# A change to a kernel

A Trainium2 kernel in Tile for eight cores. Each change is traced through the code before it is run; then its result is given, and at the end why.

## The inputs

From the reference program:

~~~python
kernel_name = 'mk_prb_d1_jaxref_r4_77c99b'
~~~

The reference program's inputs, by name, type and shape, before any split over the cores:

~~~text
L0_attn_x: bfloat16 [8, 512, 256]
L0_attn_Wqkv: bfloat16 [256, 768]
L0_attn_bqkv: bfloat16 [768]
L0_attn_Wout: bfloat16 [256, 256]
L0_attn_bout: bfloat16 [256]
L0_ffn_router_w: bfloat16 [256, 8]
L0_ffn_router_b: bfloat16 [8]
L0_ffn_w1: bfloat16 [8, 256, 1024]
L0_ffn_b1: bfloat16 [8, 1024]
L0_ffn_w2: bfloat16 [8, 1024, 256]
L0_ffn_b2: bfloat16 [8, 256]
~~~

## The kernel

This version passes the check below.

~~~python
import numpy as np
import concourse.bass as bass
import concourse.tile as tile
from concourse import mybir
from concourse.libnrt import (
    PhysicalAddress,
    get_dma_mask_from_physical,
    logical_to_physical_core_id,
)
from concourse.kernels.custom_comms.operand import DstId, remote_transfer
F32 = mybir.dt.float32
BF = mybir.dt.bfloat16
U32 = mybir.dt.uint32
AF = mybir.ActivationFunctionType
OP = mybir.AluOpType
AX = mybir.AxisListType
NE = 8
def input_shard_spec():
    return {"L0_attn_x": (("core_a", "core_b", "hbm"), None, None)}
def kernel(tc, ins, outs):
    nc = tc.nc
    x = ins["L0_attn_x"]
    wqkv, bqkv = ins["L0_attn_Wqkv"], ins["L0_attn_bqkv"]
    wout, bout = ins["L0_attn_Wout"], ins["L0_attn_bout"]
    rw, rb = ins["L0_ffn_router_w"], ins["L0_ffn_router_b"]
    w1, b1, w2, b2 = ins["L0_ffn_w1"], ins["L0_ffn_b1"], ins["L0_ffn_w2"], ins["L0_ffn_b2"]
    out = outs[0]
    p = np.arange(128)
    c64 = np.arange(64)
    maskLR = np.stack([c64[None, :] >= (p % 64)[:, None], c64[None, :] <= (p % 64)[:, None]], 1)
    hm = np.stack([(p % 32) // 16 == 0, (p % 32) // 16 == 1], 1)
    ones32 = (np.arange(32)[None, :] // 16) == (p // 64)[:, None]
    ident = np.eye(128)
    cf = np.concatenate(
        [maskLR.reshape(128, 128), hm, ones32, ident, np.tile(np.arange(8), (128, 1))], 1
    ).astype(np.float32)
    NCF = cf.shape[1]
    cf_d = nc.inline_tensor(cf)
    with tc.sbuf_pool(name="sb", bufs=1) as sb, tc.psum_pool(name="ps", bufs=1) as psp, tc.sbuf_pool(
        name="wk", bufs=2
    ) as wk, tc.sbuf_pool(name="wt", bufs=3) as wt:
        xt = sb.tile([128, 4, 256], BF, name="xt")
        nc.sync.dma_start(out=xt[:], in_=x[0].rearrange("(t p) d -> p t d", p=128))
        cft = sb.tile([128, NCF], F32, name="cft")
        nc.scalar.dma_start(out=cft[:], in_=cf_d[:])
        wq_s = sb.tile([128, 2, 768], BF, name="wq_s")
        nc.scalar.dma_start(out=wq_s[:], in_=wqkv[:, :].rearrange("(k p) n -> p k n", p=128))
        rw_s = sb.tile([128, 2, 8], BF, name="rw_s")
        nc.sync.dma_start(out=rw_s[:], in_=rw[:, :].rearrange("(k p) n -> p k n", p=128))
        bqk_s = sb.tile([128, 4], BF, name="bqk_s")
        nc.sync.dma_start(out=bqk_s[:], in_=bqkv[0:512].rearrange("(k p) -> p k", p=128))
        bvb_s = sb.tile([128, 256], BF, name="bvb_s")
        nc.sync.dma_start(out=bvb_s[:], in_=bqkv[512:768].unsqueeze(0).broadcast_to([128, 256]))
        rbb_s = sb.tile([128, 8], BF, name="rbb_s")
        nc.sync.dma_start(out=rbb_s[:], in_=rb[:].unsqueeze(0).broadcast_to([128, 8]))
        wo_s = sb.tile([128, 2, 256], BF, name="wo_s")
        nc.sync.dma_start(out=wo_s[:], in_=wout[:, :].rearrange("(k p) n -> p k n", p=128))
        b29 = sb.tile([9, 256], BF, name="b29")
        nc.sync.dma_start(out=b29[0:8, :], in_=b2[:, :])
        nc.sync.dma_start(out=b29[8:9, :], in_=bout[:].unsqueeze(0))
        b1r = sb.tile([64, 128], BF, name="b1r")
        nc.sync.dma_start(out=b1r[:], in_=b1[:, :].rearrange("e (c p) -> (e c) p", p=128))
        identb = sb.tile([128, 128], BF, name="identb")
        mlr = sb.tile([128, 2, 64], BF, name="mlr")
        on32 = sb.tile([128, 32], BF, name="on32")
        nc.vector.tensor_copy(mlr[:].rearrange("p a b -> p (a b)"), cft[:, 0:128])
        hmf = cft[:, 128:130]
        nc.vector.tensor_copy(on32[:], cft[:, 130:162])
        nc.vector.tensor_copy(identb[:], cft[:, 162:290])
        iota8 = cft[:, 290:298]
        bqkf = sb.tile([128, 4], F32, name="bqkf")
        nc.vector.tensor_copy(bqkf[:], bqk_s[:])
        kbm = sb.tile([128, 2, 2], F32, name="kbm")
        for m in range(2):
            nc.vector.tensor_scalar(kbm[:, m, :], hmf, bqkf[:, 2 + m : 3 + m], None, OP.mult)
        xn = sb.tile([128, 4, 256], BF, name="xn")
        st = sb.tile([128, 4, 6], F32, name="st")
        mv = sb.tile([128, 4, 2], F32, name="mv")
        rstd = sb.tile([128, 4], F32, name="rstd")
        epst = sb.tile([128, 1], F32, name="epst")
        nc.vector.memset(epst[:], 1e-5)
        for t in range(4):
            nc.vector.bn_stats(st[:, t, :], xt[:, t, :])
            nc.vector.bn_aggr(mv[:, t, :], st[:, t, :])
        nc.scalar.activation(rstd[:], mv[:, :, 1], AF.Ln, bias=epst[:])
        nc.scalar.activation(rstd[:], rstd[:], AF.Exp, scale=-0.5)
        for t in range(4):
            nc.vector.tensor_scalar(xn[:, t, :], xt[:, t, :], mv[:, t, 0:1], rstd[:, t : t + 1], OP.subtract, OP.mult)
        xnT = sb.tile([128, 2, 512], BF, name="xnT")
        for k in range(2):
            pt = psp.tile([128, 512], BF, name="pt", tag="a", bufs=2)
            for t in range(4):
                nc.tensor.transpose(pt[:, t * 128 : (t + 1) * 128], xn[:, t, k * 128 : (k + 1) * 128], identb[:])
            nc.vector.tensor_copy(xnT[:, k, :], pt[:])
        pl = psp.tile([128, 4, 8], F32, name="pl", tag="a", bufs=2)
        for t in range(4):
            for k in range(2):
                nc.tensor.matmul(pl[:, t, :], xnT[:, k, t * 128 : (t + 1) * 128], rw_s[:, k, :], start=(k == 0), stop=(k == 1))
        lg = sb.tile([128, 4, 8], F32, name="lg")
        nc.vector.tensor_tensor(lg[:], pl[:], rbb_s[:].unsqueeze(1).broadcast_to([128, 4, 8]), OP.add)
        mx = sb.tile([128, 4, 8], F32, name="mx")
        mi = sb.tile([128, 4, 8], U32, name="mi")
        for t in range(4):
            nc.vector.max(mx[:, t, :], lg[:, t, :])
            nc.vector.max_index(mi[:, t, :], mx[:, t, :], lg[:, t, :])
        mif = sb.tile([128, 4, 2], F32, name="mif")
        nc.vector.tensor_copy(mif[:], mi[:, :, 0:2])
        gd = sb.tile([128, 4], F32, name="gd")
        nc.vector.tensor_tensor(gd[:], mx[:, :, 1], mx[:, :, 0], OP.subtract)
        gt = sb.tile([128, 4], F32, name="gt")
        nc.scalar.activation(gt[:], gd[:], AF.Exp)
        g1 = sb.tile([128, 4, 2], F32, name="g1")
        gs = sb.tile([128, 4], F32, name="gs")
        nc.vector.tensor_scalar(gs[:], gt[:], 1.0, None, OP.add)
        nc.vector.reciprocal(g1[:, :, 0], gs[:])
        nc.vector.tensor_tensor(g1[:, :, 1], gt[:], g1[:, :, 0], OP.mult)
        oh = sb.tile([128, 4, 2, 8], F32, name="oh")
        for k in range(2):
            nc.vector.tensor_tensor(
                oh[:, :, k, :],
                iota8.unsqueeze(1).broadcast_to([128, 4, 8]),
                mif[:, :, k].unsqueeze(2).broadcast_to([128, 4, 8]),
                OP.is_equal,
            )
        G = sb.tile([128, 4, 9], F32, name="G")
        tmpg = sb.tile([128, 4, 8], F32, name="tmpg")
        nc.vector.tensor_tensor(tmpg[:], oh[:, :, 0, :], g1[:, :, 0].unsqueeze(2).broadcast_to([128, 4, 8]), OP.mult)
        nc.vector.tensor_tensor(G[:, :, 0:8], oh[:, :, 1, :], g1[:, :, 1].unsqueeze(2).broadcast_to([128, 4, 8]), OP.mult)
        nc.vector.tensor_tensor(G[:, :, 0:8], G[:, :, 0:8], tmpg[:], OP.add)
        nc.vector.memset(G[:, :, 8:9], 1.0)
        Gb = sb.tile([128, 4, 9], BF, name="Gb")
        nc.vector.tensor_copy(Gb[:], G[:])
        pg = psp.tile([9, 512], BF, name="pg", tag="a", bufs=2)
        for t in range(4):
            nc.tensor.transpose(pg[:, t * 128 : (t + 1) * 128], Gb[:, t, :], identb[:])
        GT = sb.tile([9, 512], BF, name="GT")
        nc.vector.tensor_copy(GT[:], pg[:])
        pb1 = psp.tile([128, 64], BF, name="pb1", tag="a", bufs=2)
        nc.tensor.transpose(pb1[:], b1r[:], identb[0:64, 0:64])
        b1T = sb.tile([128, 64], F32, name="b1T")
        nc.vector.tensor_copy(b1T[:], pb1[:])
        qT = sb.tile([128, 2, 512], BF, name="qT")
        Kbd = sb.tile([128, 2, 8, 2, 64], BF, name="Kbd")
        for m in range(2):
            pq = psp.tile([128, 512], F32, name="pq", tag="a", bufs=2)
            for k in range(2):
                nc.tensor.matmul(pq[:], wq_s[:, k, m * 128 : (m + 1) * 128], xnT[:, k, :], start=(k == 0), stop=(k == 1))
            nc.scalar.activation(qT[:, m, :], pq[:], AF.Identity, bias=bqkf[:, m : m + 1])
            pk = psp.tile([128, 512], F32, name="pk", tag="a", bufs=2)
            for k in range(2):
                nc.tensor.matmul(pk[:], wq_s[:, k, 256 + m * 128 : 256 + (m + 1) * 128], xnT[:, k, :], start=(k == 0), stop=(k == 1))
            for e in range(2):
                nc.vector.tensor_scalar(
                    Kbd[:, m, :, e, :],
                    pk[:].rearrange("p (b c) -> p b c", b=8),
                    hmf[:, e : e + 1],
                    kbm[:, m, e : e + 1],
                    OP.mult,
                    OP.add,
                )
        Vbd = sb.tile([128, 8, 8, 32], BF, name="Vbd")
        nc.gpsimd.memset(Vbd[:], 0.0)
        xnTd = sb.tile([128, 2, 8, 2, 64], BF, name="xnTd")
        for e in range(2):
            nc.gpsimd.tensor_copy(xnTd[:, :, :, e, :], xnT[:].rearrange("p k (b c) -> p k b c", c=64))
        for bb in range(4):
            pv = psp.tile([128, 2, 256], F32, name="pv", tag="a", bufs=2)
            for j in range(2):
                for k in range(2):
                    nc.tensor.matmul(pv[:, j, :], xnTd[:, k, 2 * bb + j, :, :], wq_s[:, k, 512:768], start=(k == 0), stop=(k == 1))
            for e in range(2):
                for j in range(2):
                    ps_ = slice(64 * e, 64 * e + 64)
                    nc.vector.tensor_tensor(
                        Vbd[ps_, 2 * bb + j, :, 16 * e : 16 * e + 16],
                        pv[ps_, j, :].rearrange("p (r e d) -> p r e d", e=2, d=16)[:, :, e, :],
                        bvb_s[ps_, :].rearrange("p (r e d) -> p r e d", e=2, d=16)[:, :, e, :],
                        OP.add,
                    )
        P = sb.tile([128, 2, 8, 4, 192], BF, name="P")
        nc.gpsimd.memset(P[:, :, 0, :, 0:64], 0.0)
        nc.gpsimd.memset(P[:, :, 7, :, 128:192], 0.0)
        aT = sb.tile([128, 2, 512], BF, name="aT")
        def win(kb):
            lo = 64 if kb == 0 else 0
            hi = 128 if kb == 7 else 192
            return lo, hi
        for m in range(2):
            num = psp.tile([128, 512], F32, name="num", tag="num")
            den = psp.tile([128, 512], F32, name="den", tag="den")
            for kc in range(4):
                for rr in range(2):
                    s_ = psp.tile([128, 2, 512], F32, name="s_", tag="s", bufs=2)
                    for r2 in range(2):
                        r = 2 * rr + r2
                        for j in range(2):
                            kb = 2 * kc + j
                            lo, hi = win(kb)
                            q0 = 64 * kb - 64 + lo
                            nc.tensor.matmul(
                                s_[:, r2, j * 192 + lo : j * 192 + hi],
                                Kbd[32 * r : 32 * r + 32, m, kb, :, :],
                                qT[32 * r : 32 * r + 32, m, q0 : q0 + hi - lo],
                                start=True,
                                stop=True,
                            )
                    if kc in (1, 2):
                        nc.scalar.activation(
                            P[:, m, 2 * kc : 2 * kc + 2, 2 * rr : 2 * rr + 2, :].rearrange("p b r c -> p r b c"),
                            s_[:, :, 0:384].rearrange("p r (b c) -> p r b c", b=2),
                            AF.Exp,
                            scale=0.25,
                        )
                    else:
                        for j in range(2):
                            kb = 2 * kc + j
                            lo, hi = win(kb)
                            nc.scalar.activation(
                                P[:, m, kb, 2 * rr : 2 * rr + 2, lo:hi],
                                s_[:, :, j * 192 + lo : j * 192 + hi],
                                AF.Exp,
                                scale=0.25,
                            )
                pm = P[:, m, 2 * kc : 2 * kc + 2, :, :].rearrange("p b r (s c) -> p (b r) s c", c=64)[:, :, 0:3:2, :]
                nc.vector.tensor_tensor(pm, pm, mlr[:].unsqueeze(1).broadcast_to([128, 8, 2, 64]), OP.mult)
                for j in range(2):
                    kb = 2 * kc + j
                    lo, hi = win(kb)
                    q0 = 64 * kb - 64 + lo
                    for dst, wsrc in ((num, None), (den, on32)):
                        for r in range(4):
                            nc.tensor.matmul(
                                dst[32 * r : 32 * r + 32, q0 : q0 + hi - lo],
                                Vbd[:, kb, 4 * m + r, :] if wsrc is None else on32[:],
                                P[:, m, kb, r, lo:hi],
                                start=(kb == 0),
                                stop=(kb == 7),
                                skip_group_check=True,
                                tile_position=(0, 32 * r),
                            )
            rec = wk.tile([128, 512], F32, name="rec")
            nc.vector.reciprocal(rec[:], den[:])
            nc.vector.tensor_tensor(aT[:, m, :], num[:], rec[:], OP.mult)
        acc = sb.tile([128, 4, 256], F32, name="acc")
        for t in range(4):
            po = psp.tile([128, 256], F32, name="po", tag="a", bufs=2)
            ts_ = slice(t * 128, (t + 1) * 128)
            for m in range(2):
                nc.tensor.matmul(po[:], aT[:, m, ts_], wo_s[:, m, :], start=(m == 0), stop=False)
            nc.tensor.matmul(po[:], GT[:, ts_], b29[:], start=False, stop=True)
            nc.vector.tensor_tensor(acc[:, t, :], po[:], xt[:, t, :], OP.add)
        for e in range(NE):
            w1t = wt.tile([128, 2, 1024], BF, name="w1t")
            nc.sync.dma_start(out=w1t[:], in_=w1[e].rearrange("(k p) h -> p k h", p=128))
            w2t = wt.tile([128, 8, 256], BF, name="w2t")
            nc.scalar.dma_start(out=w2t[:], in_=w2[e].rearrange("(c p) d -> p c d", p=128))
            hT = wk.tile([128, 8, 512], BF, name="hT")
            for c in range(8):
                ph = psp.tile([128, 512], F32, name="ph", tag="s", bufs=2)
                for k in range(2):
                    nc.tensor.matmul(ph[:], w1t[:, k, c * 128 : (c + 1) * 128], xnT[:, k, :], start=(k == 0), stop=(k == 1))
                nc.scalar.activation(hT[:, c, :], ph[:], AF.Relu, bias=b1T[:, e * 8 + c : e * 8 + c + 1])
            for t in range(4):
                py = psp.tile([128, 256], F32, name="py", tag="a", bufs=2)
                for c in range(8):
                    nc.tensor.matmul(py[:], hT[:, c, t * 128 : (t + 1) * 128], w2t[:, c, :], start=(c == 0), stop=(c == 7))
                nc.vector.scalar_tensor_tensor(acc[:, t, :], py[:], G[:, t, e : e + 1], acc[:, t, :], OP.mult, OP.add)
        mine = sb.tile([128, 4, 256], BF, name="mine")
        nc.vector.tensor_copy(mine[:], acc[:])
        every = sb.tile([128, 8, 1024], BF, name="every")
        gather_to_rank0(tc, out, every, mine)
def gather_to_rank0(tc, out, every, mine):
    nc = tc.nc
    ov = out[:, :, :].rearrange("r (t p) d -> p r t d", p=128)
    with tc.collective(replica_groups=[list(range(8))], shared_outs=[every[:]], sems=1) as cc:
        (sem,) = cc.sems
        for arm in tc.SwitchCoreId([mybir.EngineType.Pool, mybir.EngineType.SP], n=512):
            rank = arm.logical % 8
            dst = logical_to_physical_core_id((arm.logical - rank) % 128, arm.node_id_4, trn_type="TRN2")
            pa = PhysicalAddress.from_phys(dst)
            mask = get_dma_mask_from_physical(arm.pa.phys, dst)
            if rank != 0:
                cc.remote_dma_fused(
                    [
                        remote_transfer(
                            dst_ids=[DstId(rid=pa.rid, pnc=pa.pnc)],
                            dma_engine_mask=mask,
                            remote_sem=sem.sem,
                            src=mine[:].rearrange("p t d -> p (t d)"),
                            dst=every[:, rank, :],
                        )
                    ]
                )
            else:
                cc.wait_entry_barrier(synchronizes=[every[:]])
                total = 0
                for r in range(1, 8):
                    src = logical_to_physical_core_id((arm.logical + r) % 128, arm.node_id_4, trn_type="TRN2")
                    total += bin(get_dma_mask_from_physical(src, dst)).count("1")
                nc.sync.dma_start(out=ov[:, 0, :, :], in_=mine[:])
                cc.wait_inc(sem, total, acquire=[every[:]])
                nc.sync.dma_start(
                    out=ov[:, 1:8, :, :], in_=every[:, 1:8, :].rearrange("p r (t d) -> p r t d", t=4)
                )
~~~

## The check

Each version is built for the chip and then run in the instruction-level simulator with its race detector on. The run must end, and the outputs must be finite and agree with the reference within bounds. A version can fail by a data race, a semaphore race, a deadlock, NaN or inf, wrong values, a read of memory that it has not written, or a refusal by the build. The simulator fills memory that was never written with NaN and refuses most reads of bytes that still belong to an earlier tile. Tile gives a tile its slot at its first write; tiles of one tag take their slots in the order in which the code first writes them, while other ready work may be reordered; a deadlock over slots is found when the kernel is built.

## Change 1, to the kernel above

~~~diff
--- before.py
+++ after.py
@@ -11,10 +11,14 @@
 F32 = mybir.dt.float32
 BF = mybir.dt.bfloat16
 U32 = mybir.dt.uint32
+I32 = mybir.dt.int32
+F16 = mybir.dt.float16
 AF = mybir.ActivationFunctionType
 OP = mybir.AluOpType
 AX = mybir.AxisListType
+ET = mybir.EngineType
 NE = 8
+W = 256
 def input_shard_spec():
     return {"L0_attn_x": (("core_a", "core_b", "hbm"), None, None)}
 def kernel(tc, ins, outs):
@@ -30,49 +34,57 @@
     maskLR = np.stack([c64[None, :] >= (p % 64)[:, None], c64[None, :] <= (p % 64)[:, None]], 1)
     hm = np.stack([(p % 32) // 16 == 0, (p % 32) // 16 == 1], 1)
     ones32 = (np.arange(32)[None, :] // 16) == (p // 64)[:, None]
-    ident = np.eye(128)
-    cf = np.concatenate(
-        [maskLR.reshape(128, 128), hm, ones32, ident, np.tile(np.arange(8), (128, 1))], 1
-    ).astype(np.float32)
-    NCF = cf.shape[1]
-    cf_d = nc.inline_tensor(cf)
-    with tc.sbuf_pool(name="sb", bufs=1) as sb, tc.psum_pool(name="ps", bufs=1) as psp, tc.sbuf_pool(
-        name="wk", bufs=2
-    ) as wk, tc.sbuf_pool(name="wt", bufs=3) as wt:
+    tok = np.stack([p + 128 * t for t in range(4)], 1)
+    tabs = [
+        ("iota1", np.tile(np.arange(1, 513), (128, 1))),
+        ("iota0", np.tile(np.arange(512), (128, 1))),
+        ("tri", p[:, None] < p[None, :]),
+        ("ones", np.ones((128, 128))),
+        ("ident", np.eye(128)),
+        ("mlr", maskLR.reshape(128, 128)),
+        ("on32", ones32),
+        ("hm", hm),
+        ("iota8", np.tile(np.arange(8), (128, 1))),
+        ("tok", tok),
+    ]
+    off, o = {}, 0
+    for n_, a in tabs:
+        off[n_] = (o, o + a.shape[1])
+        o += a.shape[1]
+    ch_d = nc.inline_tensor(np.concatenate([a.astype(np.float16) for _, a in tabs], 1))
+    with tc.sbuf_pool(name="sb", bufs=1) as sb, tc.psum_pool(name="ps", bufs=1) as psp, tc.sbuf_pool(name="wk", bufs=2) as wk:
         xt = sb.tile([128, 4, 256], BF, name="xt")
-        nc.sync.dma_start(out=xt[:], in_=x[0].rearrange("(t p) d -> p t d", p=128))
-        cft = sb.tile([128, NCF], F32, name="cft")
-        nc.scalar.dma_start(out=cft[:], in_=cf_d[:])
+        nc.sync.dma_start(out=xt[:, 0:2, :], in_=x[0, 0:256].rearrange("(t p) d -> p t d", p=128))
+        nc.scalar.dma_start(out=xt[:, 2:4, :], in_=x[0, 256:512].rearrange("(t p) d -> p t d", p=128))
+        nc.scalar.preload_act_table_set("natural_log_exp_and_others")
         wq_s = sb.tile([128, 2, 768], BF, name="wq_s")
-        nc.scalar.dma_start(out=wq_s[:], in_=wqkv[:, :].rearrange("(k p) n -> p k n", p=128))
+        nc.sync.dma_start(out=wq_s[:], in_=wqkv[:, :].rearrange("(k p) n -> p k n", p=128))
+        cht = sb.tile([128, o], F16, name="cht")
+        nc.sync.dma_start(out=cht[:], in_=ch_d[:])
+        tab = {k: cht[:, a:b] for k, (a, b) in off.items()}
         rw_s = sb.tile([128, 2, 8], BF, name="rw_s")
         nc.sync.dma_start(out=rw_s[:], in_=rw[:, :].rearrange("(k p) n -> p k n", p=128))
-        bqk_s = sb.tile([128, 4], BF, name="bqk_s")
-        nc.sync.dma_start(out=bqk_s[:], in_=bqkv[0:512].rearrange("(k p) -> p k", p=128))
-        bvb_s = sb.tile([128, 256], BF, name="bvb_s")
-        nc.sync.dma_start(out=bvb_s[:], in_=bqkv[512:768].unsqueeze(0).broadcast_to([128, 256]))
         rbb_s = sb.tile([128, 8], BF, name="rbb_s")
         nc.sync.dma_start(out=rbb_s[:], in_=rb[:].unsqueeze(0).broadcast_to([128, 8]))
+        brow = sb.tile([70, 128], BF, name="brow")
+        nc.sync.dma_start(out=brow[0:6, :], in_=bqkv[:].rearrange("(c p) -> c p", p=128))
+        nc.sync.dma_start(out=brow[6:70, :], in_=b1[:, :].rearrange("e (c p) -> (e c) p", p=128))
         wo_s = sb.tile([128, 2, 256], BF, name="wo_s")
         nc.sync.dma_start(out=wo_s[:], in_=wout[:, :].rearrange("(k p) n -> p k n", p=128))
         b29 = sb.tile([9, 256], BF, name="b29")
-        nc.sync.dma_start(out=b29[0:8, :], in_=b2[:, :])
-        nc.sync.dma_start(out=b29[8:9, :], in_=bout[:].unsqueeze(0))
-        b1r = sb.tile([64, 128], BF, name="b1r")
-        nc.sync.dma_start(out=b1r[:], in_=b1[:, :].rearrange("e (c p) -> (e c) p", p=128))
-        identb = sb.tile([128, 128], BF, name="identb")
-        mlr = sb.tile([128, 2, 64], BF, name="mlr")
-        on32 = sb.tile([128, 32], BF, name="on32")
-        nc.vector.tensor_copy(mlr[:].rearrange("p a b -> p (a b)"), cft[:, 0:128])
-        hmf = cft[:, 128:130]
-        nc.vector.tensor_copy(on32[:], cft[:, 130:162])
-        nc.vector.tensor_copy(identb[:], cft[:, 162:290])
-        iota8 = cft[:, 290:298]
-        bqkf = sb.tile([128, 4], F32, name="bqkf")
-        nc.vector.tensor_copy(bqkf[:], bqk_s[:])
-        kbm = sb.tile([128, 2, 2], F32, name="kbm")
-        for m in range(2):
-            nc.vector.tensor_scalar(kbm[:, m, :], hmf, bqkf[:, 2 + m : 3 + m], None, OP.mult)
+        bo_s = sb.tile([1, 256], BF, name="bo_s")
+        nc.sync.dma_start(out=b29[1:9, :], in_=b2[:, :])
+        nc.sync.dma_start(out=bo_s[:], in_=bout[:].unsqueeze(0))
+        w1t = sb.tile([128, NE, 2, 1024], BF, name="w1t")
+        w2t = sb.tile([128, NE, 8, 256], BF, name="w2t")
+        for e in range(NE):
+            nc.sync.dma_start(out=w1t[:, e], in_=w1[e].rearrange("(k p) h -> p k h", p=128))
+            nc.sync.dma_start(out=w2t[:, e], in_=w2[e].rearrange("(c p) d -> p c d", p=128))
+        wz = sb.tile([128, 512], BF, name="wz")
+        nc.vector.memset(wz[:], 0.0)
+        pw = psp.tile([128, 512], F32, name="pw", tag="a", bufs=2)
+        for _ in range(11):
+            nc.tensor.matmul(pw[:], wz[:, 0:128], wz[:], start=True, stop=True)
         xn = sb.tile([128, 4, 256], BF, name="xn")
         st = sb.tile([128, 4, 6], F32, name="st")
         mv = sb.tile([128, 4, 2], F32, name="mv")
@@ -82,20 +94,42 @@
         for t in range(4):
             nc.vector.bn_stats(st[:, t, :], xt[:, t, :])
             nc.vector.bn_aggr(mv[:, t, :], st[:, t, :])
-        nc.scalar.activation(rstd[:], mv[:, :, 1], AF.Ln, bias=epst[:])
-        nc.scalar.activation(rstd[:], rstd[:], AF.Exp, scale=-0.5)
+            if t % 2:
+                u = slice(t - 1, t + 1)
+                nc.scalar.activation(rstd[:, u], mv[:, u, 1], AF.Ln, bias=epst[:])
+                nc.scalar.activation(rstd[:, u], rstd[:, u], AF.Exp, scale=-0.5)
         for t in range(4):
             nc.vector.tensor_scalar(xn[:, t, :], xt[:, t, :], mv[:, t, 0:1], rstd[:, t : t + 1], OP.subtract, OP.mult)
+        identb = sb.tile([128, 128], BF, name="identb")
+        nc.scalar.copy(identb[:], tab["ident"])
+        mlr = sb.tile([128, 2, 64], BF, name="mlr")
+        nc.gpsimd.tensor_copy(mlr[:].rearrange("p a b -> p (a b)"), tab["mlr"])
+        on32 = sb.tile([128, 32], BF, name="on32")
+        nc.gpsimd.tensor_copy(on32[:], tab["on32"])
+        hmf = sb.tile([128, 2], F32, name="hmf")
+        nc.gpsimd.tensor_copy(hmf[:], tab["hm"])
+        Vbd = sb.tile([128, 8, 8, 32], BF, name="Vbd")
+        nc.gpsimd.memset(Vbd[:], 0.0)
+        P = sb.tile([128, 2, 4, 8, 192], BF, name="P")
+        nc.gpsimd.memset(P[:, :, :, 0, 0:64], 0.0)
+        nc.gpsimd.memset(P[:, :, :, 7, 128:192], 0.0)
         xnT = sb.tile([128, 2, 512], BF, name="xnT")
         for k in range(2):
             pt = psp.tile([128, 512], BF, name="pt", tag="a", bufs=2)
             for t in range(4):
                 nc.tensor.transpose(pt[:, t * 128 : (t + 1) * 128], xn[:, t, k * 128 : (k + 1) * 128], identb[:])
-            nc.vector.tensor_copy(xnT[:, k, :], pt[:])
+            if k:
+                nc.scalar.copy(xnT[:, k, :], pt[:])
+            else:
+                nc.vector.tensor_copy(xnT[:, k, :], pt[:])
         pl = psp.tile([128, 4, 8], F32, name="pl", tag="a", bufs=2)
         for t in range(4):
             for k in range(2):
                 nc.tensor.matmul(pl[:, t, :], xnT[:, k, t * 128 : (t + 1) * 128], rw_s[:, k, :], start=(k == 0), stop=(k == 1))
+        bcol = sb.tile([128, 70], F32, name="bcol")
+        pb = psp.tile([128, 70], BF, name="pb", tag="a", bufs=2)
+        nc.tensor.transpose(pb[:], brow[:], identb[0:70, 0:70])
+        nc.scalar.copy(bcol[:], pb[:])
         lg = sb.tile([128, 4, 8], F32, name="lg")
         nc.vector.tensor_tensor(lg[:], pl[:], rbb_s[:].unsqueeze(1).broadcast_to([128, 4, 8]), OP.add)
         mx = sb.tile([128, 4, 8], F32, name="mx")
@@ -105,6 +139,26 @@
             nc.vector.max_index(mi[:, t, :], mx[:, t, :], lg[:, t, :])
         mif = sb.tile([128, 4, 2], F32, name="mif")
         nc.vector.tensor_copy(mif[:], mi[:, :, 0:2])
+        oh = sb.tile([128, 4, 2, 8], F32, name="oh")
+        for k in range(2):
+            nc.vector.tensor_tensor(
+                oh[:, :, k, :],
+                tab["iota8"].unsqueeze(1).broadcast_to([128, 4, 8]),
+                mif[:, :, k].unsqueeze(2).broadcast_to([128, 4, 8]),
+                OP.is_equal,
+            )
+        msk = sb.tile([128, 4, 8], F16, name="msk")
+        nc.vector.tensor_tensor(msk[:], oh[:, :, 0, :], oh[:, :, 1, :], OP.add)
+        pp = psp.tile([128, 5, 8], F32, name="pp", tag="a", bufs=2)
+        for t in range(5):
+            for u in range(min(t, 3) + 1):
+                nc.tensor.matmul(
+                    pp[:, t, :], tab["tri"] if u == t else tab["ones"], msk[:, u, :], start=(u == 0), stop=(u == min(t, 3))
+                )
+        R1 = sb.tile([128, 4, 8], F32, name="R1")
+        nc.vector.scalar_tensor_tensor(R1[:], pp[:, 0:4, :], 1.0, msk[:], OP.add, OP.mult)
+        cnt = sb.tile([128, 8], F32, name="cnt")
+        nc.vector.tensor_copy(cnt[:], pp[:, 4, :])
         gd = sb.tile([128, 4], F32, name="gd")
         nc.vector.tensor_tensor(gd[:], mx[:, :, 1], mx[:, :, 0], OP.subtract)
         gt = sb.tile([128, 4], F32, name="gt")
@@ -114,159 +168,303 @@
         nc.vector.tensor_scalar(gs[:], gt[:], 1.0, None, OP.add)
         nc.vector.reciprocal(g1[:, :, 0], gs[:])
         nc.vector.tensor_tensor(g1[:, :, 1], gt[:], g1[:, :, 0], OP.mult)
-        oh = sb.tile([128, 4, 2, 8], F32, name="oh")
+        G = sb.tile([128, 4, 8], F32, name="G")
+        nc.vector.tensor_tensor(oh[:], oh[:], g1[:].unsqueeze(3).broadcast_to([128, 4, 2, 8]), OP.mult)
+        nc.vector.tensor_tensor(G[:], oh[:, :, 0, :], oh[:, :, 1, :], OP.add)
+        info = sb.tile([128, 4, 8, 2], F16, name="info")
+        nc.vector.tensor_copy(info[:, :, :, 1], G[:])
+        nc.gpsimd.tensor_copy(info[:, :, :, 0], tab["tok"].unsqueeze(2).broadcast_to([128, 4, 8]))
+        Gb = sb.tile([128, 4, 9], BF, name="Gb")
+        nc.gpsimd.memset(Gb[:, :, 0:1], 1.0)
+        nc.gpsimd.tensor_copy(Gb[:, :, 1:9], G[:])
+        ri = sb.tile([128, 16], I32, name="ri")
+        nc.vector.tensor_scalar(ri[:, 0:8], cnt[:], 1.0, float(W), OP.max, OP.min)
+        rf = sb.tile([128, 8], F32, name="rf")
+        nc.vector.tensor_scalar(rf[:], cnt[:], 128.5, 255.0, OP.is_gt, OP.mult)
+        nc.vector.tensor_scalar(ri[:, 8:16], rf[:], 1.0, None, OP.add)
+        fo = sb.tile([128, 8], F32, name="fo")
+        nc.vector.tensor_scalar(fo[:], cnt[:], W + 0.5, None, OP.is_gt)
+        inc = sb.tile([128, 8], F32, name="inc")
+        on8 = sb.tile([128, 8], F32, name="on8")
+        nc.gpsimd.memset(on8[:], 1.0)
+        nc.vector.tensor_tensor_scan(inc[:], on8[:], fo[:], 0.0, OP.mult, OP.add)
+        sel = sb.tile([128, 3, 8], F32, name="sel")
+        for j in range(3):
+            nc.vector.scalar_tensor_tensor(sel[:, j, :], inc[:], float(j + 1), fo[:], OP.is_equal, OP.mult)
+        sn = sb.tile([128, 2, 3, 8], F32, name="sn")
+        nc.vector.tensor_tensor(sn[:, 0], sel[:], cnt[:].unsqueeze(1).broadcast_to([128, 3, 8]), OP.mult)
+        nc.vector.tensor_tensor(sn[:, 1], sel[:], tab["iota8"].unsqueeze(1).broadcast_to([128, 3, 8]), OP.mult)
+        snr = sb.tile([128, 2, 3], F32, name="snr")
+        nc.vector.tensor_reduce(snr[:], sn[:], AX.X, OP.add)
+        ro = sb.tile([128, 7], I32, name="ro")
+        nc.vector.tensor_scalar(ro[:, 0:3], snr[:, 0, :], -float(W), 1.0, OP.add, OP.max)
+        nc.vector.tensor_copy(ro[:, 3:6], snr[:, 1, :])
+        nc.vector.tensor_copy(ro[:, 6:7], inc[:, 7:8])
+        qT = sb.tile([128, 2, 512], BF, name="qT")
+        kT = sb.tile([128, 2, 512], BF, name="kT")
+        Kbd = sb.tile([128, 2, 8, 2, 64], BF, name="Kbd")
+        for m in range(2):
+            pk = psp.tile([128, 512], F32, name="pk", tag="a", bufs=2)
+            for k in range(2):
+                nc.tensor.matmul(pk[:], wq_s[:, k, 256 + m * 128 : 256 + (m + 1) * 128], xnT[:, k, :], start=(k == 0), stop=(k == 1))
+            nc.scalar.activation(kT[:, m, :], pk[:], AF.Identity, bias=bcol[:, 2 + m : 3 + m])
+            for e in range(2):
+                nc.vector.tensor_scalar(
+                    Kbd[:, m, :, e, :], kT[:, m, :].rearrange("p (b c) -> p b c", b=8), hmf[:, e : e + 1], None, OP.mult
+                )
+            pq = psp.tile([128, 512], F32, name="pq", tag="a", bufs=2)
+            for k in range(2):
+                nc.tensor.matmul(pq[:], wq_s[:, k, m * 128 : (m + 1) * 128], xnT[:, k, :], start=(k == 0), stop=(k == 1))
+            nc.scalar.activation(qT[:, m, :], pq[:], AF.Identity, bias=bcol[:, m : m + 1])
+        xnTd = sb.tile([128, 2, 8, 2, 64], BF, name="xnTd")
         for k in range(2):
-            nc.vector.tensor_tensor(
-                oh[:, :, k, :],
-                iota8.unsqueeze(1).broadcast_to([128, 4, 8]),
-                mif[:, :, k].unsqueeze(2).broadcast_to([128, 4, 8]),
-                OP.is_equal,
-            )
-        G = sb.tile([128, 4, 9], F32, name="G")
-        tmpg = sb.tile([128, 4, 8], F32, name="tmpg")
-        nc.vector.tensor_tensor(tmpg[:], oh[:, :, 0, :], g1[:, :, 0].unsqueeze(2).broadcast_to([128, 4, 8]), OP.mult)
-        nc.vector.tensor_tensor(G[:, :, 0:8], oh[:, :, 1, :], g1[:, :, 1].unsqueeze(2).broadcast_to([128, 4, 8]), OP.mult)
-        nc.vector.tensor_tensor(G[:, :, 0:8], G[:, :, 0:8], tmpg[:], OP.add)
-        nc.vector.memset(G[:, :, 8:9], 1.0)
-        Gb = sb.tile([128, 4, 9], BF, name="Gb")
-        nc.vector.tensor_copy(Gb[:], G[:])
+            for e in range(2):
+                nc.gpsimd.tensor_copy(xnTd[:, k, :, e, :], xnT[:, k, :].rearrange("p (b c) -> p b c", c=64))
+        for bb in range(4):
+            pv = psp.tile([128, 2, 256], F32, name="pv", tag="a", bufs=2)
+            for j in range(2):
+                kb = 2 * bb + j
+                for k in range(2):
+                    nc.tensor.matmul(
+                        pv[:, j, :],
+                        xnTd[:, k, kb, :, :],
+                        wq_s[:, k, 512:768],
+                        start=(k == 0),
+                        stop=(k == 1),
+                    )
+            for e in range(2):
+                ps_ = slice(64 * e, 64 * e + 64)
+                o_ = Vbd[ps_, 2 * bb : 2 * bb + 2, :, 16 * e : 16 * e + 16]
+                i_ = pv[ps_, :, :].rearrange("p j (r e d) -> p j r e d", e=2, d=16)[:, :, :, e, :]
+                if e:
+                    nc.scalar.copy(o_, i_)
+                else:
+                    nc.vector.tensor_copy(o_, i_)
+        bvb = sb.tile([128, 2], BF, name="bvb")
+        nc.gpsimd.tensor_copy(bvb[:], bcol[:, 4:6])
+        pbo = psp.tile([1, 256], F32, name="pbo", tag="a", bufs=2)
+        for k in range(2):
+            nc.tensor.matmul(pbo[:], bvb[:, k : k + 1], wo_s[:, k, :], start=(k == 0), stop=(k == 1))
+        nc.vector.tensor_tensor(b29[0:1, :], pbo[:], bo_s[:], OP.add)
         pg = psp.tile([9, 512], BF, name="pg", tag="a", bufs=2)
         for t in range(4):
             nc.tensor.transpose(pg[:, t * 128 : (t + 1) * 128], Gb[:, t, :], identb[:])
         GT = sb.tile([9, 512], BF, name="GT")
-        nc.vector.tensor_copy(GT[:], pg[:])
-        pb1 = psp.tile([128, 64], BF, name="pb1", tag="a", bufs=2)
-        nc.tensor.transpose(pb1[:], b1r[:], identb[0:64, 0:64])
-        b1T = sb.tile([128, 64], F32, name="b1T")
-        nc.vector.tensor_copy(b1T[:], pb1[:])
-        qT = sb.tile([128, 2, 512], BF, name="qT")
-        Kbd = sb.tile([128, 2, 8, 2, 64], BF, name="Kbd")
-        for m in range(2):
-            pq = psp.tile([128, 512], F32, name="pq", tag="a", bufs=2)
-            for k in range(2):
-                nc.tensor.matmul(pq[:], wq_s[:, k, m * 128 : (m + 1) * 128], xnT[:, k, :], start=(k == 0), stop=(k == 1))
-            nc.scalar.activation(qT[:, m, :], pq[:], AF.Identity, bias=bqkf[:, m : m + 1])
-            pk = psp.tile([128, 512], F32, name="pk", tag="a", bufs=2)
-            for k in range(2):
-                nc.tensor.matmul(pk[:], wq_s[:, k, 256 + m * 128 : 256 + (m + 1) * 128], xnT[:, k, :], start=(k == 0), stop=(k == 1))
-            for e in range(2):
-                nc.vector.tensor_scalar(
-                    Kbd[:, m, :, e, :],
-                    pk[:].rearrange("p (b c) -> p b c", b=8),
-                    hmf[:, e : e + 1],
-                    kbm[:, m, e : e + 1],
+        nc.scalar.copy(GT[:], pg[:])
+        aT = sb.tile([128, 2, 512], BF, name="aT")
+        with tc.psum_pool(name="pa", bufs=1) as pa:
+            def win(kb):
+                return (64 if kb == 0 else 0), (128 if kb == 7 else 192)
+            s4 = pa.tile([128, 4, 512], F32, name="s4")
+            num = pa.tile([128, 512], F32, name="num")
+            den = pa.tile([128, 512], F32, name="den")
+            def scores(m, kb):
+                lo, hi = win(kb)
+                q0 = 64 * kb - 64 + lo
+                b = 256 * (kb % 2)
+                for r in range(4):
+                    nc.tensor.matmul(
+                        s4[:, r, b + lo : b + hi],
+                        Kbd[32 * r : 32 * r + 32, m, kb, :, :],
+                        qT[32 * r : 32 * r + 32, m, q0 : q0 + hi - lo],
+                        start=True,
+                        stop=True,
+                    )
+            def probs(m, kb):
+                lo, hi = win(kb)
+                b = 256 * (kb % 2)
+                nc.scalar.activation(P[:, m, :, kb, lo:hi], s4[:, :, b + lo : b + hi], AF.Exp, scale=0.25)
+                pm = P[:, m, :, kb, :].rearrange("p r (s c) -> p r s c", c=64)[:, :, 0:3:2, :]
+                nc.vector.tensor_tensor(pm, pm, mlr[:].unsqueeze(1).broadcast_to([128, 4, 2, 64]), OP.mult)
+            def values(m, kb):
+                lo, hi = win(kb)
+                q0 = 64 * kb - 64 + lo
+                for dst in (num, den):
+                    for r in range(4):
+                        nc.tensor.matmul(
+                            dst[32 * r : 32 * r + 32, q0 : q0 + hi - lo],
+                            Vbd[:, kb, 4 * m + r, :] if dst is num else on32[:],
+                            P[:, m, r, kb, lo:hi],
+                            start=(kb == 0),
+                            stop=(kb == 7),
+                            skip_group_check=True,
+                            tile_position=(0, 32 * r),
+                        )
+            def divide(m):
+                rec = wk.tile([128, 512], F32, name="rec")
+                nc.scalar.activation(rec[:], den[:], AF.Ln)
+                nc.scalar.activation(rec[:], rec[:], AF.Exp, scale=-1.0)
+                nc.vector.tensor_tensor(aT[:, m, :], num[:], rec[:], OP.mult)
+            steps = [(m, kb) for m in range(2) for kb in range(8)]
+            for i in range(len(steps) + 1):
+                if i < len(steps):
+                    scores(*steps[i])
+                    probs(*steps[i])
+                if i:
+                    values(*steps[i - 1])
+                    if steps[i - 1][1] == 7:
+                        divide(steps[i - 1][0])
+            xe = sb.tile([128, NE, 2, W], BF, name="xe")
+            Pc = sb.tile([128, NE, 2, 512], BF, name="Pc")
+            si = sb.tile([128, NE, 2, 2], F32, name="si")
+            def onehot(dst, r1, base):
+                for t in range(4):
+                    nc.vector.tensor_scalar(dst[:, t, :], tab["iota1"][:, base : base + W], r1(t), None, OP.is_equal)
+            def shaped(ap, sr):
+                return ap if sr is None else ap.shape_from_register(sr)
+            def gather(dst, oh_, eng, sr):
+                px = psp.tile([128, 2, W], F32, name="px", tag="a", bufs=2)
+                for k in range(2):
+                    for t in range(4):
+                        nc.tensor.matmul(
+                            shaped(px[:, k, :], sr if t else None),
+                            xn[:, t, k * 128 : (k + 1) * 128],
+                            shaped(oh_[:, t, :], sr if t else None),
+                            start=(t == 0),
+                            stop=(t == 3),
+                        )
+                if eng is nc.scalar:
+                    eng.copy(dst, px[:])
+                else:
+                    eng.tensor_copy(dst, px[:])
+            def combine_matrix(pc, si_, oh_, info_):
+                psi = psp.tile([128, 2, 2], F32, name="psi", tag="a", bufs=2)
+                for i in range(2):
+                    for t in range(4):
+                        nc.tensor.matmul(psi[:, i, :], oh_[:, t, i * 128 : (i + 1) * 128], info_(t), start=(t == 0), stop=(t == 3))
+                nc.vector.tensor_copy(si_, psi[:])
+                for i in range(2):
+                    nc.vector.tensor_scalar(pc[:, i, :], tab["iota0"], si_[:, i, 0:1], si_[:, i, 1:2], OP.is_equal, OP.mult)
+            srs = []
+            for e in range(NE):
+                n_e = nc.tensor.value_load(ri[0:1, e : e + 1], min_val=1, max_val=W)
+                sra = nc.tensor.shape_register(2 * e)
+                nc.tensor.move_shape([sra], [[(1, n_e)]])
+                srs.append(sra)
+                oo = wk.tile([128, 4, W], BF, name="oo", bufs=4)
+                onehot(oo, lambda t: R1[:, t, e : e + 1], 0)
+                gather(xe[:, e], oo, nc.scalar if e % 2 else nc.vector, sra)
+                combine_matrix(Pc[:, e], si[:, e], oo, lambda t: info[:, t, e, :])
+            def prepare(j):
+                tm = wk.tile([128, 4, 8], F32, name="tm")
+                rj = wk.tile([128, 4], F32, name="rj")
+                ij = wk.tile([128, 4, 2], F16, name="ij")
+                sj = sel[:, j, :].unsqueeze(1).broadcast_to([128, 4, 8])
+                nc.vector.tensor_tensor(tm[:], R1[:], sj, OP.mult)
+                nc.vector.tensor_reduce(rj[:], tm[:], AX.X, OP.add)
+                tg = wk.tile([128, 4, 8], F32, name="tg")
+                gj = wk.tile([128, 4], F32, name="gj")
+                nc.vector.tensor_tensor(tg[:], G[:], sj, OP.mult)
+                nc.vector.tensor_reduce(gj[:], tg[:], AX.X, OP.add)
+                nc.vector.tensor_copy(ij[:, :, 1], gj[:])
+                nc.vector.tensor_copy(ij[:, :, 0], tab["tok"])
+                bj = wk.tile([128, 8], F32, name="bj", bufs=3)
+                be = wk.tile([128, 8, 8], F32, name="be")
+                nc.vector.tensor_tensor(
+                    be[:],
+                    bcol[:, 6:70].rearrange("p (e c) -> p c e", c=8),
+                    sel[:, j, :].unsqueeze(1).broadcast_to([128, 8, 8]),
                     OP.mult,
-                    OP.add,
-                )
-        Vbd = sb.tile([128, 8, 8, 32], BF, name="Vbd")
-        nc.gpsimd.memset(Vbd[:], 0.0)
-        xnTd = sb.tile([128, 2, 8, 2, 64], BF, name="xnTd")
-        for e in range(2):
-            nc.gpsimd.tensor_copy(xnTd[:, :, :, e, :], xnT[:].rearrange("p k (b c) -> p k b c", c=64))
-        for bb in range(4):
-            pv = psp.tile([128, 2, 256], F32, name="pv", tag="a", bufs=2)
-            for j in range(2):
-                for k in range(2):
-                    nc.tensor.matmul(pv[:, j, :], xnTd[:, k, 2 * bb + j, :, :], wq_s[:, k, 512:768], start=(k == 0), stop=(k == 1))
-            for e in range(2):
-                for j in range(2):
-                    ps_ = slice(64 * e, 64 * e + 64)
-                    nc.vector.tensor_tensor(
-                        Vbd[ps_, 2 * bb + j, :, 16 * e : 16 * e + 16],
-                        pv[ps_, j, :].rearrange("p (r e d) -> p r e d", e=2, d=16)[:, :, e, :],
-                        bvb_s[ps_, :].rearrange("p (r e d) -> p r e d", e=2, d=16)[:, :, e, :],
-                        OP.add,
+                )
+                nc.vector.tensor_reduce(bj[:], be[:], AX.X, OP.add)
+                oo = wk.tile([128, 4, W], BF, name="oo", bufs=4)
+                onehot(oo, lambda t: rj[:, t : t + 1], W)
+                xo = wk.tile([128, 2, W], BF, name="xo", bufs=3)
+                gather(xo[:], oo, nc.scalar, None)
+                po_ = wk.tile([128, 2, 512], BF, name="po_", bufs=3)
+                so = wk.tile([128, 2, 2], F32, name="so")
+                combine_matrix(po_, so, oo, lambda t: ij[:, t, :])
+                return xo, po_, bj
+            pre = prepare(0)
+        with tc.psum_pool(name="pf", bufs=1, reuse_waits="tile") as pf:
+            phs = [pf.tile([128, 512], F32, name=f"ph{i}") for i in range(4)]
+            pout = pf.tile([128, 4, 256], F32, name="pout")
+            for t in range(4):
+                nc.tensor.matmul(pout[:, t, :], GT[:, t * 128 : (t + 1) * 128], b29[:], start=(t % 2 == 0), stop=False, skip_group_check=True)
+            def expert(e, xe_, pc, w1e, w2e, bias, sra, srb, py):
+                hT = wk.tile([128, 8, W], BF, name="hT", bufs=3)
+                for c in range(8):
+                    ph = phs[c % 4][:, 0:W]
+                    for k in range(2):
+                        s_ = None if e == 0 and k == 0 and c < 4 else sra
+                        nc.tensor.matmul(shaped(ph, s_), w1e(k, c), shaped(xe_[:, k, :], s_), start=(k == 0), stop=(k == 1))
+                    if c % 2:
+                        nc.scalar.activation(hT[:, c, :], ph, AF.Relu, bias=bias(c))
+                    else:
+                        nc.vector.tensor_scalar(hT[:, c, :], ph, bias(c), 0.0, OP.add, OP.max)
+                for i in range(2):
+                    for c in range(8):
+                        nc.tensor.matmul(
+                            shaped(py[:, i, :], srb if i else None),
+                            hT[:, c, i * 128 : (i + 1) * 128],
+                            shaped(w2e(c), srb if i else None),
+                            start=(c == 0),
+                            stop=(c == 7),
+                        )
+                ys = wk.tile([128, 2, 256], BF, name="ys")
+                if e is None or e % 2:
+                    nc.vector.tensor_copy(ys[:], py[:])
+                else:
+                    nc.scalar.copy(ys[:], py[:])
+                for t in range(4):
+                    for i in range(2):
+                        nc.tensor.matmul(
+                            shaped(pout[:, t, :], srb if i else None),
+                            pc[:, i, t * 128 : (t + 1) * 128],
+                            shaped(ys[:, i, :], srb if i else None),
+                            start=False,
+                            stop=False,
+                            skip_group_check=True,
+                        )
+            pys = [psp.tile([128, 2, 256], F32, name=f"py{i}", tag="a", bufs=2) for i in range(2)]
+            for e in range(NE):
+                sra, srb = srs[e], None
+                if e > 1:
+                    m_e = nc.tensor.value_load(ri[0:1, 8 + e : 9 + e], min_val=1, max_val=256)
+                    srb = nc.tensor.shape_register(2 * e + 1)
+                    nc.tensor.move_shape([srb], [[(1, m_e)]])
+                expert(
+                    e,
+                    xe[:, e],
+                    Pc[:, e],
+                    lambda k, c: w1t[:, e, k, c * 128 : (c + 1) * 128],
+                    lambda c: w2t[:, e, c, :],
+                    lambda c: bcol[:, 6 + 8 * e + c : 7 + 8 * e + c],
+                    sra,
+                    srb,
+                    pys[e % 2],
+                )
+            for t in range(4):
+                for m in range(2):
+                    nc.tensor.matmul(
+                        pout[:, t, :], aT[:, m, t * 128 : (t + 1) * 128], wo_s[:, m, :], start=False, stop=False, skip_group_check=True
                     )
-        P = sb.tile([128, 2, 8, 4, 192], BF, name="P")
-        nc.gpsimd.memset(P[:, :, 0, :, 0:64], 0.0)
-        nc.gpsimd.memset(P[:, :, 7, :, 128:192], 0.0)
-        aT = sb.tile([128, 2, 512], BF, name="aT")
-        def win(kb):
-            lo = 64 if kb == 0 else 0
-            hi = 128 if kb == 7 else 192
-            return lo, hi
-        for m in range(2):
-            num = psp.tile([128, 512], F32, name="num", tag="num")
-            den = psp.tile([128, 512], F32, name="den", tag="den")
-            for kc in range(4):
-                for rr in range(2):
-                    s_ = psp.tile([128, 2, 512], F32, name="s_", tag="s", bufs=2)
-                    for r2 in range(2):
-                        r = 2 * rr + r2
-                        for j in range(2):
-                            kb = 2 * kc + j
-                            lo, hi = win(kb)
-                            q0 = 64 * kb - 64 + lo
-                            nc.tensor.matmul(
-                                s_[:, r2, j * 192 + lo : j * 192 + hi],
-                                Kbd[32 * r : 32 * r + 32, m, kb, :, :],
-                                qT[32 * r : 32 * r + 32, m, q0 : q0 + hi - lo],
-                                start=True,
-                                stop=True,
-                            )
-                    if kc in (1, 2):
-                        nc.scalar.activation(
-                            P[:, m, 2 * kc : 2 * kc + 2, 2 * rr : 2 * rr + 2, :].rearrange("p b r c -> p r b c"),
-                            s_[:, :, 0:384].rearrange("p r (b c) -> p r b c", b=2),
-                            AF.Exp,
-                            scale=0.25,
-                        )
-                    else:
-                        for j in range(2):
-                            kb = 2 * kc + j
-                            lo, hi = win(kb)
-                            nc.scalar.activation(
-                                P[:, m, kb, 2 * rr : 2 * rr + 2, lo:hi],
-                                s_[:, :, j * 192 + lo : j * 192 + hi],
-                                AF.Exp,
-                                scale=0.25,
-                            )
-                pm = P[:, m, 2 * kc : 2 * kc + 2, :, :].rearrange("p b r (s c) -> p (b r) s c", c=64)[:, :, 0:3:2, :]
-                nc.vector.tensor_tensor(pm, pm, mlr[:].unsqueeze(1).broadcast_to([128, 8, 2, 64]), OP.mult)
-                for j in range(2):
-                    kb = 2 * kc + j
-                    lo, hi = win(kb)
-                    q0 = 64 * kb - 64 + lo
-                    for dst, wsrc in ((num, None), (den, on32)):
-                        for r in range(4):
-                            nc.tensor.matmul(
-                                dst[32 * r : 32 * r + 32, q0 : q0 + hi - lo],
-                                Vbd[:, kb, 4 * m + r, :] if wsrc is None else on32[:],
-                                P[:, m, kb, r, lo:hi],
-                                start=(kb == 0),
-                                stop=(kb == 7),
-                                skip_group_check=True,
-                                tile_position=(0, 32 * r),
-                            )
-            rec = wk.tile([128, 512], F32, name="rec")
-            nc.vector.reciprocal(rec[:], den[:])
-            nc.vector.tensor_tensor(aT[:, m, :], num[:], rec[:], OP.mult)
-        acc = sb.tile([128, 4, 256], F32, name="acc")
+            def overflow(j, xo, po_, bj):
+                n_j = nc.tensor.value_load(ro[0:1, j : j + 1], min_val=1, max_val=W)
+                e_j = nc.tensor.value_load(ro[0:1, 3 + j : 4 + j], min_val=0, max_val=7)
+                sra = nc.tensor.shape_register(0)
+                nc.tensor.move_shape([sra], [[(1, n_j)]])
+                expert(
+                    None,
+                    xo,
+                    po_,
+                    lambda k, c: w1t[:, bass.ds(e_j, 1), k, c * 128 : (c + 1) * 128].rearrange("p a b -> p (a b)"),
+                    lambda c: w2t[:, bass.ds(e_j, 1), c, :].rearrange("p a b -> p (a b)"),
+                    lambda c: bj[:, c : c + 1],
+                    sra,
+                    None,
+                    psp.tile([128, 2, 256], F32, name="pyo", tag="a", bufs=2),
+                )
+            nov = nc.values_load(ro[0:1, 6:7], engines=(ET.PE, ET.Activation, ET.DVE), min_val=0, max_val=3)
+            with tc.If(nov > 0):
+                overflow(0, *pre)
+                with tc.If(nov > 1):
+                    overflow(1, *prepare(1))
+                    with tc.If(nov > 2):
+                        overflow(2, *prepare(2))
+        mine = sb.tile([128, 4, 256], BF, name="mine")
         for t in range(4):
-            po = psp.tile([128, 256], F32, name="po", tag="a", bufs=2)
-            ts_ = slice(t * 128, (t + 1) * 128)
-            for m in range(2):
-                nc.tensor.matmul(po[:], aT[:, m, ts_], wo_s[:, m, :], start=(m == 0), stop=False)
-            nc.tensor.matmul(po[:], GT[:, ts_], b29[:], start=False, stop=True)
-            nc.vector.tensor_tensor(acc[:, t, :], po[:], xt[:, t, :], OP.add)
-        for e in range(NE):
-            w1t = wt.tile([128, 2, 1024], BF, name="w1t")
-            nc.sync.dma_start(out=w1t[:], in_=w1[e].rearrange("(k p) h -> p k h", p=128))
-            w2t = wt.tile([128, 8, 256], BF, name="w2t")
-            nc.scalar.dma_start(out=w2t[:], in_=w2[e].rearrange("(c p) d -> p c d", p=128))
-            hT = wk.tile([128, 8, 512], BF, name="hT")
-            for c in range(8):
-                ph = psp.tile([128, 512], F32, name="ph", tag="s", bufs=2)
-                for k in range(2):
-                    nc.tensor.matmul(ph[:], w1t[:, k, c * 128 : (c + 1) * 128], xnT[:, k, :], start=(k == 0), stop=(k == 1))
-                nc.scalar.activation(hT[:, c, :], ph[:], AF.Relu, bias=b1T[:, e * 8 + c : e * 8 + c + 1])
-            for t in range(4):
-                py = psp.tile([128, 256], F32, name="py", tag="a", bufs=2)
-                for c in range(8):
-                    nc.tensor.matmul(py[:], hT[:, c, t * 128 : (t + 1) * 128], w2t[:, c, :], start=(c == 0), stop=(c == 7))
-                nc.vector.scalar_tensor_tensor(acc[:, t, :], py[:], G[:, t, e : e + 1], acc[:, t, :], OP.mult, OP.add)
-        mine = sb.tile([128, 4, 256], BF, name="mine")
-        nc.vector.tensor_copy(mine[:], acc[:])
+            nc.vector.tensor_tensor(mine[:, t, :], pout[:, t, :], xt[:, t, :], OP.add)
         every = sb.tile([128, 8, 1024], BF, name="every")
         gather_to_rank0(tc, out, every, mine)
 def gather_to_rank0(tc, out, every, mine):
~~~

### Trace

1. Hunks in order.
 - New names I32, F16, ET, W=256. One fp16 table `cht`.
 - `xt` arrives by two DMAs. All experts' weights stay resident in `w1t`, `w2t`.
 - `brow` and `bcol` carry the biases; `b29` has row 0 = output bias, rows 1..8 = b2. Eleven warm-up matmuls go to `pw`, tag "a".
 - Routing ranks: `pp`, `R1`, `cnt`, `ri`, `ro`, `sel`.
 - Attention runs in PSUM pool `pa` (`s4`, `num`, `den`), pipelined by one block.
 - Tokens are gathered per expert (`xe`, `Pc`). Experts run in pool `pf` (`phs`, `pout`) with shape registers, then three nested `If`s for overflow.
 - The last add reads `pout`. `gather_to_rank0` is unchanged.

2. PSUM space. Tag "a" takes 2 banks. `pa`: `s4` 4 banks, `num` and `den` 1 each, so 8 in all. `pf`: four `phs` banks and `pout` at 4096 B, 2 banks, again 8, once `pa` has closed. It fits exactly.

3. SBUF bytes per partition.
 - xt 2048, wq_s 3072, cht 1582×2=3164, rw/rbb 48, brow 256, wo 1024, b29 and bo 1024: 10636.
 - w1t and w2t 65536, giving 76172. wz, xn, identb, mlr, on32 3648, giving 79820. Vbd 4096 and P 24576, giving 108492.
 - xnT 2048, bcol 280, qT and kT 4096, Kbd and xnTd 8192, GT 1024, aT 2048: 126180. xe 8192, Pc 16384, mine 2048, every 16384: 169188.
 - wk: rec 4096, oo 8192, xo 3072, po_ 6144, hT 12288, ys 2048: 205028.
 - Small tiles are about 2200 in `sb` and 1300 in `wk`, plus some rounding: near 209200. The Trainium skill gives about 208 KiB usable, 212992. It fits with about 4 KiB spare.

4. Tag "a" order: pw, pt, pt, pl, pb, pp, four pk/pq, four pv, pbo, pg, nine px/psi pairs, py0, py1, pyo. Does a holder wait for a later tile? `pl` is drained by `lg`, `pb` by `bcol`; neither needs `pp`. py0 holds its slot through e=6 and py1 through e=7, and no other tag "a" tile is first written in that span; `pre = prepare(0)` precedes them. No cycle appears.

5. Ranks. `tri` is p<j, so `pp[:, t]` is the count in earlier tiles plus earlier rows; t=4 sums four `ones` products to the total. `R1` = (rank+1)·mask, 0 for non-members, and `iota1` starts at 1, so non-members match no slot. Values up to 512 are exact in fp16.

6. Gather with a short shape. `px[:, k, :]` has t=0 with `sr if t else None`, so all 256 columns are written with start; t=1..3 touch only n_e columns. Slots at or past `cnt` have all-zero one-hot columns, so the skipped additions are zeros. cnt=0 gives n_e=1, also zero.

7. Does an expert read unwritten `ph`? For e=0, c=0..3, k=0 the full 256 columns are written. At e=0, c=4 `phs[0]` is rewritten only over n_e columns; the tail keeps c=0's data, since start clears bits and not data, as the Trainium skill states. The tail is finite and becomes junk in `hT`. `Pc` has zero gate there (`si` is (0,0)), so junk times 0 is 0.

8. Does `py` do the same? e=0 and e=1 have srb None and fill both tiles. For e=2, cnt at most 128 gives m_e=1: `py[:, 1, 0:1]` is renewed, the rest stale but finite. The `pout` product for i=1 then adds one column of zeros. Above 128, m_e=256. Starting i=1 clears the bank's bits after i=0 is complete, which harms nothing.

9. `pout`: t=0 starts bank 0 and t=1 overwrites on clear bits; t=2 and t=3 likewise in bank 1. One tensor's bank accesses by PE keep queue order. Every later matmul has start=False, so the attention and expert terms add. Nothing else starts in those banks.

10. Attention. kb=0 gives lo=64, q0=0, width 128; kb=1 covers 0..192; kb=7 covers 384..512. Columns 128..192 are first met at kb=1 with clear bits. `scores` puts row tile r in bank r, so two row tiles never share a bank. The next block writes the other half while ACT may read: Tile tracks by bank and serialises that. The P edges masked at kb=0 and kb=7 come from the GpSimd memsets.

11. Bias moves. Softmax weights sum to 1, so the v bias passes through `wo_s`: `pbo` is added to `bo_s` into row 0, and `Gb` column 0 is 1. `bcol` columns 2+m, m, 4:6 and 6+8e+c match `brow`'s rows. Row 0 starts at partition 0. No mismatch.

12. Overflow. 1024 assignments leave at most three experts above 256, matching nov in 0..3. Ranks 257..512 match `iota1[:, 256:512]`. Unselected j gives all-zero `rj`. Engines inside the `If` are PE, ACT and DVE, those loaded by `values_load`.

13. Operand legality. GpSimd touches only SBUF. DVE instructions with a PSUM input take one (`pp` with `msk`, `num` with `rec`, `pbo` with `bo_s`). `combine_matrix` mixes bf16 weights with fp16 moving data; the Trainium skill states no rule against it. `preload_act_table_set` and the shape registers are builder calls whose checks are not printed.

14. The last read: `nc.vector.tensor_tensor(mine[:, t, :], pout[:, t, :], ...)` stands at the outer indentation, after `pf` has closed. Who could take those banks? No PSUM tile is created after it, so the bytes remain `pout`'s. Whether the builder objects to a tile named after its pool is closed is not shown.

15. Weighing. No printed line gives a race, a wrong index, an unwritten read or a slot cycle. The riskiest new access is the full read of partly rewritten `ph`, closed by `s_ = None if e == 0 and k == 0 and c < 4 else sra`. The remaining doubt is a builder refusal, over `pout` outside its pool or the mixed matmul. A pass is expected.

Verdict before the run: it passes the check (chance of passing: 69 in 100).

### Result

The version passed the check.

## Why change 1 passed

A near version deadlocked:

~~~text
concourse.bass_interp.DeadlockException: Deadlock detected!
Tile bj_1567 (needed by I-1555, BassTileConditionalBlock from kernel.py::461) is waiting for a slot of tag 'bj' (without tag= or offset=, a tile's tag is its name) of pool 'wk' (bufs=2); only 1 of that tag's slots is held (by bj_1435), but this control-flow block can't start until as many are free as its body uses.
If the tiles on a line above must be live at the same time, raise bufs= for their tag or give some of them another tag.
Core 0 deadlocked waiting for tile slot bj_1567 (space=SB, bytes=4096, tag=Some("bj_wk_102")) in instruction I-1555
~~~

From that version to this one (the hunks that bear on the fault; one other is left out):

~~~diff
--- before.py
+++ after.py
@@ -346,4 +346,35 @@
                 gather(xe[:, e], oo, nc.scalar if e % 2 else nc.vector, sra)
                 combine_matrix(Pc[:, e], si[:, e], oo, lambda t: info[:, t, e, :])
+            def prepare(j):
+                tm = wk.tile([128, 4, 8], F32, name="tm")
+                rj = wk.tile([128, 4], F32, name="rj")
+                ij = wk.tile([128, 4, 2], F16, name="ij")
+                sj = sel[:, j, :].unsqueeze(1).broadcast_to([128, 4, 8])
+                nc.vector.tensor_tensor(tm[:], R1[:], sj, OP.mult)
+                nc.vector.tensor_reduce(rj[:], tm[:], AX.X, OP.add)
+                tg = wk.tile([128, 4, 8], F32, name="tg")
+                gj = wk.tile([128, 4], F32, name="gj")
+                nc.vector.tensor_tensor(tg[:], G[:], sj, OP.mult)
+                nc.vector.tensor_reduce(gj[:], tg[:], AX.X, OP.add)
+                nc.vector.tensor_copy(ij[:, :, 1], gj[:])
+                nc.vector.tensor_copy(ij[:, :, 0], tab["tok"])
+                bj = wk.tile([128, 8], F32, name="bj", bufs=3)
+                be = wk.tile([128, 8, 8], F32, name="be")
+                nc.vector.tensor_tensor(
+                    be[:],
+                    bcol[:, 6:70].rearrange("p (e c) -> p c e", c=8),
+                    sel[:, j, :].unsqueeze(1).broadcast_to([128, 8, 8]),
+                    OP.mult,
+                )
+                nc.vector.tensor_reduce(bj[:], be[:], AX.X, OP.add)
+                oo = wk.tile([128, 4, W], BF, name="oo", bufs=4)
+                onehot(oo, lambda t: rj[:, t : t + 1], W)
+                xo = wk.tile([128, 2, W], BF, name="xo", bufs=3)
+                gather(xo[:], oo, nc.scalar, None)
+                po_ = wk.tile([128, 2, 512], BF, name="po_", bufs=3)
+                so = wk.tile([128, 2, 2], F32, name="so")
+                combine_matrix(po_, so, oo, lambda t: ij[:, t, :])
+                return xo, po_, bj
+            pre = prepare(0)
         with tc.psum_pool(name="pf", bufs=1, reuse_waits="tile") as pf:
             phs = [pf.tile([128, 512], F32, name=f"ph{i}") for i in range(4)]
@@ -409,34 +440,4 @@
                         pout[:, t, :], aT[:, m, t * 128 : (t + 1) * 128], wo_s[:, m, :], start=False, stop=False, skip_group_check=True
                     )
-            def prepare(j):
-                tm = wk.tile([128, 4, 8], F32, name="tm")
-                rj = wk.tile([128, 4], F32, name="rj")
-                ij = wk.tile([128, 4, 2], F16, name="ij")
-                sj = sel[:, j, :].unsqueeze(1).broadcast_to([128, 4, 8])
-                nc.vector.tensor_tensor(tm[:], R1[:], sj, OP.mult)
-                nc.vector.tensor_reduce(rj[:], tm[:], AX.X, OP.add)
-                tg = wk.tile([128, 4, 8], F32, name="tg")
-                gj = wk.tile([128, 4], F32, name="gj")
-                nc.vector.tensor_tensor(tg[:], G[:], sj, OP.mult)
-                nc.vector.tensor_reduce(gj[:], tg[:], AX.X, OP.add)
-                nc.vector.tensor_copy(ij[:, :, 1], gj[:])
-                nc.vector.tensor_copy(ij[:, :, 0], tab["tok"])
-                bj = wk.tile([128, 8], F32, name="bj")
-                be = wk.tile([128, 8, 8], F32, name="be")
-                nc.vector.tensor_tensor(
-                    be[:],
-                    bcol[:, 6:70].rearrange("p (e c) -> p c e", c=8),
-                    sel[:, j, :].unsqueeze(1).broadcast_to([128, 8, 8]),
-                    OP.mult,
-                )
-                nc.vector.tensor_reduce(bj[:], be[:], AX.X, OP.add)
-                oo = wk.tile([128, 4, W], BF, name="oo", bufs=4)
-                onehot(oo, lambda t: rj[:, t : t + 1], W)
-                xo = wk.tile([128, 2, W], BF, name="xo")
-                gather(xo[:], oo, nc.scalar, None)
-                po_ = wk.tile([128, 2, 512], BF, name="po_")
-                so = wk.tile([128, 2, 2], F32, name="so")
-                combine_matrix(po_, so, oo, lambda t: ij[:, t, :])
-                return xo, po_, bj
             def overflow(j, xo, po_, bj):
                 n_j = nc.tensor.value_load(ro[0:1, j : j + 1], min_val=1, max_val=W)
~~~

The place most easily broken is the slot use around `with tc.If(nov > 0):`. `pre = prepare(0)` runs before the block, and its `xo`, `po_` and `bj` are first read inside it, by `overflow(0, *pre)`. Each therefore keeps its slot until the block runs. The body also calls `prepare(1)` and `prepare(2)`, so it writes two more tiles of each of the three tags.

The deciding rule comes from the message: a control-flow block "can't start until as many are free as its body uses". One held plus two in the body makes three. The lines that keep it right are `bufs=3` on `bj`, `xo` and `po_` in `prepare`.

The near version had plain `name="bj"`, `name="xo"` and `name="po_"` in pool `wk` with `bufs=2`. With `bj_1435` held, one slot was free, and the message says that this was fewer than the body uses. The near version's own calls of `prepare` and its `If` lines are not printed; if they match the calls here, `bj_1435` is the tile of `prepare(0)` and the body needed two. Which of the `If`s stands at line 461 is not shown either. The holder then likely waits for the conditional code that reads it, and the block for the holder. The message names `bj`; that `xo` and `po_` would block the same way is likely, not run.

The rule cannot demand one slot per written tile. `ys` is written three times in the body with two slots, and the version passed, so the demand is likely capped at the tag's slots. No tile of `ys` is needed across the block's start.

The move of `prepare` alone, without the counts, is not run. The near build yields no program.

On a chip. No chip run of this version is shown, and a pass in the simulator leaves that open.

The trace in hindsight. The forecast was right, but without the case's main risk. Step 4 tested slot cycles for tag "a" only, and step 12 tested the overflow blocks for counts, ranks and engines. Neither asked which `wk` tiles are held when the `If` starts.

Step 4 is also false in its tail, "py0, py1, pyo": the code continues px, psi, pyo, px, psi, pyo for the nested `prepare` calls.

Step 3's total is sound: 205028, plus about 2124 and 1248 for small tiles.

Steps 13 and 14 rested on builder checks that are not printed. The result settles for the checker that the mixed bf16 and fp16 matmul, the register calls and the read of `pout` after `pf` closes are accepted.

To carry over. When a tile is made before a `tc.If` and read inside it, while an `If` nested in the body, which does not read that tile, makes more tiles of the same tag, count the held tile plus the nested `If`'s tiles against that tag's `bufs`, for every tag the helper returns.
